# A change to a kernel

A Trainium2 kernel in Tile. Each change is traced through the code before it is run; then its result is given, and at the end why.

## The inputs

From the reference program:

~~~python
kernel_name = 'mk_seq_preln_d1_jaxref_r8_f338ad'
_drawn_inputs = setup_inputs
def setup_inputs(seed: int=0):
    np.random.seed(seed)
    _w = jnp.asarray
    def _L0_attn_setup():
        import jax, jax.numpy as jnp
        import numpy as np
        B, S, E, H, D = (4, 256, 128, 16, 64)
        def _large_negative_number(dtype):
            return jnp.asarray(-0.7 * jnp.finfo(dtype).max, dtype=dtype)
        key = jax.random.key(seed)
        k1, k2, k3 = jax.random.split(key, 3)
        x = jax.random.normal(k1, (B, S, E), dtype=jnp.float32)
        qkv_w = jax.random.normal(k2, (E, H, 3 * D), dtype=jnp.float32) * (1.0 / np.sqrt(E))
        qkv_b = jnp.zeros((H, 3 * D), dtype=jnp.float32)
        out_w = jax.random.normal(k3, (H, D, E), dtype=jnp.float32) * (1.0 / np.sqrt(H * D))
        out_b = jnp.zeros((E,), dtype=jnp.float32)
        return {'x': x, 'qkv_w': qkv_w, 'qkv_b': qkv_b, 'out_w': out_w, 'out_b': out_b}
    _L0_attn_in = _L0_attn_setup()
    def _L0_ffn_setup():
        import jax, jax.numpy as jnp
        import numpy as np
        TOP_K = 2
        def _ffn(x, gw, uw, dw):
            return jax.nn.silu(x @ gw.T) * (x @ uw.T) @ dw.T
        key = jax.random.key(seed)
        ks = jax.random.split(key, 8)
        w = lambda k, shape: jax.random.normal(k, shape, jnp.float32) * 0.02
        return dict(x=jax.random.normal(ks[0], (4, 256, 128), jnp.float32), gate_w=w(ks[1], (8, 128)), expert_gate=w(ks[2], (8, 352, 128)), expert_up=w(ks[3], (8, 352, 128)), expert_down=w(ks[4], (8, 128, 352)), shared_gate=w(ks[5], (352, 128)), shared_up=w(ks[6], (352, 128)), shared_down=w(ks[7], (128, 352)))
    _L0_ffn_in = _L0_ffn_setup()
    _d = {'L0_attn_x': _L0_attn_in['x'], 'L0_attn_qkv_w': _L0_attn_in['qkv_w'], 'L0_attn_qkv_b': _L0_attn_in['qkv_b'], 'L0_attn_out_w': _L0_attn_in['out_w'], 'L0_attn_out_b': _L0_attn_in['out_b'], 'L0_ffn_gate_w': _L0_ffn_in['gate_w'], 'L0_ffn_expert_gate': _L0_ffn_in['expert_gate'], 'L0_ffn_expert_up': _L0_ffn_in['expert_up'], 'L0_ffn_expert_down': _L0_ffn_in['expert_down'], 'L0_ffn_shared_gate': _L0_ffn_in['shared_gate'], 'L0_ffn_shared_up': _L0_ffn_in['shared_up'], 'L0_ffn_shared_down': _L0_ffn_in['shared_down']}
    _x0 = _d['L0_attn_x']
    _d['L0_attn_x'] = jax.random.normal(jax.random.fold_in(jax.random.key(seed), 1), (1, 2048, 128), dtype=_x0.dtype)
    del _x0
    return _d
def setup_inputs(seed=0):
    import zlib
    import numpy as np
    out = dict(_drawn_inputs(seed))
    spreads = {'L0_attn_qkv_b': (0.0, 0.1), 'L0_attn_out_b': (0.0, 0.1)}
    factors = {'L0_ffn_gate_w': 8.0,
     'L0_ffn_expert_gate': 8.0,
     'L0_ffn_expert_up': 8.0,
     'L0_ffn_expert_down': 8.0,
     'L0_ffn_shared_gate': 5.962,
     'L0_ffn_shared_up': 5.923,
     'L0_ffn_shared_down': 5.963}
    for name, (base, spread) in spreads.items():
        noise = np.random.default_rng([zlib.crc32(name.encode()), seed]).standard_normal(out[name].shape)
        drawn = base * np.exp(spread * noise) if base else spread * noise
        out[name] = jnp.asarray(drawn.astype(out[name].dtype))
    for name, factor in factors.items():
        out[name] = (out[name] * factor).astype(out[name].dtype)
    return out
~~~

## The kernel

This version passes the check below.

~~~python
from contextlib import ExitStack
import concourse.bass as bass
import concourse.tile as tile
from concourse import mybir
from concourse._compat import with_exitstack
from concourse.bass import ts
from concourse.masks import make_identity
F32 = mybir.dt.float32
F32R = mybir.dt.float32r
BF16 = mybir.dt.bfloat16
AF = mybir.ActivationFunctionType
ALU = mybir.AluOpType
AX = mybir.AxisListType
P = 128
W = 512
F32_MAX = 3.4028234663852886e38
MASKED = -0.7 * F32_MAX
LN_EPS = 1e-5
@with_exitstack
def attention_then_moe(
    ctx: ExitStack,
    tc: tile.TileContext,
    x: bass.AP,
    qkv_w: bass.AP,
    qk_b: bass.AP,
    v_b: bass.AP,
    out_w: bass.AP,
    out_b: bass.AP,
    gate_w: bass.AP,
    w_gate: bass.AP,
    w_up: bass.AP,
    w_down: bass.AP,
    out: bass.AP,
):
    nc = tc.nc
    _, S, E = x.shape
    _, _, H, D = qkv_w.shape
    F, NX, _ = w_down.shape
    NE = NX - 1
    NT = S // P
    NP = H // 2
    NG = S // W
    NB = W // P
    SCALE = 1.0 / D**0.5
    FCH = [(f0, min(P, F - f0)) for f0 in range(0, F, P)]
    NFC = len(FCH)
    x2 = x.rearrange("b (t p) e -> p (b t) e", p=P)
    out2 = out.rearrange("b (t p) e -> p (b t) e", p=P)
    const = ctx.enter_context(tc.tile_pool(name="const", bufs=1))
    small = ctx.enter_context(tc.tile_pool(name="small", bufs=3))
    xr = const.tile([P, NT, E], F32, name="xr")
    for g in range(NG):
        nc.sync.dma_start(xr[:, ts(g, NB), :], x2[:, ts(g, NB), :])
    bqk = const.tile([P, 2, NP], F32, name="bqk")
    wo = const.tile([P, NP, E], F32, name="wo")
    gwT = const.tile([E, NE], F32, name="gwT")
    bvT = const.tile([P, NP], F32, name="bvT")
    ob = const.tile([P, E], F32, name="ob")
    nc.scalar.preload_act_table_set("natural_log_exp_and_others")
    ident = const.tile([P, P], F32, name="ident")
    make_identity(nc, ident)
    ones = const.tile([P, D], F32, name="ones")
    nc.vector.memset(ones, 1.0)
    mask = const.tile([P, W], F32, name="mask")
    nc.gpsimd.memset(mask, 0.0)
    nc.gpsimd.affine_select(
        out=mask[:, W - P :],
        in_=mask[:, W - P :],
        compare_op=ALU.is_ge,
        fill=MASKED,
        base=0,
        pattern=[[-1, P]],
        channel_multiplier=1,
    )
    enum = const.tile([P, NB, NE], F32, name="enum")
    for e in range(NE):
        nc.gpsimd.memset(enum[:, :, e : e + 1], float(e - NE))
    comb = const.tile([P, NT, NE], F32, name="comb")
    psum = ctx.enter_context(tc.tile_pool(name="psum", bufs=2, space=bass.MemoryType.PSUM))
    def bank(name):
        return psum.tile([P, W], F32, tag="m", name=name)
    def layernorm(g, tag, norm):
        stats = small.tile([P, NB, 6], F32, tag="stats", name=f"stats_{tag}{g}")
        mv = small.tile([P, NB, 2], F32, tag="mv", name=f"mv_{tag}{g}")
        for t in range(NB):
            nc.vector.bn_stats(stats[:, t, :], xr[:, NB * g + t, :])
        for t in range(NB):
            nc.vector.bn_aggr(mv[:, t, :], stats[:, t, :])
        ve = small.tile([P, NB], F32, tag="ve", name=f"ve_{tag}{g}")
        nc.vector.tensor_scalar_add(ve, mv[:, :, 1], LN_EPS)
        rstd = small.tile([P, NB], F32, tag="rstd", name=f"rstd_{tag}{g}")
        nc.scalar.activation(rstd, ve, AF.Ln)
        nc.scalar.activation(rstd, rstd, AF.Exp, scale=-0.5)
        fix = small.tile([P, NB], F32, tag="fix", name=f"fix_{tag}{g}")
        nc.vector.tensor_mul(fix, rstd, rstd)
        nc.vector.tensor_mul(fix, fix, ve)
        nc.vector.tensor_scalar(fix, fix, -0.5, 1.5, ALU.mult, ALU.add)
        nc.vector.tensor_mul(rstd, rstd, fix)
        xn = norm.tile([P, NB, E], F32, tag="aT", name=f"xn_{tag}{g}", bufs=3)
        for t in range(NB):
            nc.vector.tensor_scalar(
                xn[:, t, :],
                xr[:, NB * g + t, :],
                mv[:, t, 0:1],
                rstd[:, t : t + 1],
                ALU.subtract,
                ALU.mult,
            )
        return xn
    def transposed(g, xn, tag):
        pt = bank(f"pt_{tag}{g}")
        for t in range(NB):
            nc.tensor.transpose(pt[:, ts(t, P)], xn[:, t, :], ident)
        return pt
    def route(g, zT):
        def t8(tag):
            return small.tile([P, NB, NE], F32, tag=tag, name=f"{tag}_{g}")
        def t1(tag):
            return small.tile([P, NB], F32, tag=tag, name=f"{tag}_{g}")
        def wide(t):
            return t.unsqueeze(2).to_broadcast([P, NB, NE])
        pr = bank(f"pr_{g}")
        for t in range(NB):
            nc.tensor.matmul(
                pr[:, ts(t, NE)], zT[:, ts(NB * g + t, P)], gwT, start=True, stop=True
            )
        lg = t8("lg")
        nc.vector.tensor_copy(lg.rearrange("p t e -> p (t e)"), pr[:, : NB * NE])
        def first_best(logits, k):
            best = t1(f"best{k}")
            nc.vector.tensor_reduce(best, logits, AX.X, ALU.max)
            eq = t8(f"eq{k}")
            nc.vector.tensor_tensor(eq, logits, wide(best), ALU.is_equal)
            nc.vector.tensor_mul(eq, eq, enum)
            low = t1(f"low{k}")
            nc.vector.tensor_reduce(low, eq, AX.X, ALU.min)
            hot = t8(f"hot{k}")
            nc.vector.tensor_tensor(hot, enum, wide(low), ALU.is_equal)
            return best, hot
        best, hot1 = first_best(lg, 1)
        rest = t8("rest")
        nc.vector.scalar_tensor_tensor(rest, hot1, -0.9 * F32_MAX, lg, ALU.mult, ALU.add)
        _, hot2 = first_best(rest, 2)
        nc.vector.tensor_add(hot1, hot1, hot2)
        pe = t8("pe")
        nc.vector.tensor_sub(pe, lg, wide(best))
        nc.scalar.activation(pe, pe, AF.Exp)
        tot = t1("tot")
        nc.vector.tensor_reduce(tot, pe, AX.X, ALU.add)
        nc.vector.reciprocal(tot, tot)
        nc.vector.tensor_mul(pe, pe, wide(tot))
        nc.vector.tensor_mul(pe, pe, hot1)
        top = t1("top")
        nc.vector.tensor_reduce(top, pe, AX.X, ALU.add)
        nc.vector.tensor_scalar_add(top, top, 1e-20)
        nc.vector.reciprocal(top, top)
        nc.vector.tensor_mul(comb[:, ts(g, NB), :], pe, wide(top))
    at = ExitStack()
    pool = at.enter_context(tc.tile_pool(name="attn", bufs=2))
    psp = at.enter_context(tc.tile_pool(name="psp", bufs=2, space=bass.MemoryType.PSUM))
    once = at.enter_context(tc.tile_pool(name="once", bufs=1))
    QD = 4
    raws, whls = {}, {}
    def load_w(q):
        raws[q] = pool.tile([E, 3, QD, D], F32, tag="wq", name=f"wq_{q}")
        nc.scalar.dma_start(raws[q], qkv_w[:, :, ts(q, QD), :])
    def split_w(q, engs):
        raw = raws.pop(q)
        t = pool.tile([E, 2, 3, QD, D], F32R, tag="whl", name=f"whl_{q}")
        engs[0](t[:, 0], raw)
        engs[1](t[:, 1], raw, t[:, 0].bitcast(F32))
        whls[q] = t
    load_w(0)
    nc.scalar.dma_start(bqk, qk_b)
    load_w(1)
    nc.sync.dma_start(wo, out_w.rearrange("(j two) d e -> (two d) j e", two=2))
    nc.sync.dma_start(bvT, v_b)
    nc.sync.dma_start(ob, out_b.partition_broadcast(P))
    nc.sync.dma_start(gwT, gate_w)
    xh = once.tile([E, S], F32R, name="xh")
    xl = once.tile([E, S], F32R, name="xl")
    Q = 32
    negs = []
    for r in range(2):
        neg = once.tile([P, NB, Q + 1], F32, name=f"neg{r}")
        nc.vector.memset(neg, 0.0)
        negs.append(neg)
    NK = 2 * NG - 1
    kts = []
    for r in range(NK):
        kt = once.tile([P, 4, W], F32R, name=f"kt{r}")
        for sl in (1, 3):
            nc.scalar.activation(
                kt[D : D + 1, sl, :], mask[D : D + 1, :], AF.Exp, scale=0.0
            )
        kts.append(kt)
    steps = [(j, g) for j in range(NP) for g in range(NG)]
    qts, vts = {}, {}
    made, maxed = set(), set()
    def kt_of(j, g):
        return kts[(j * NG + g) % NK]
    act = nc.scalar.activation
    up, dn = slice(0, D), slice(D, 2 * D)
    def qk_parts(s, which):
        j, g = steps[s]
        held = {}
        def low(dst, rows, hi):
            nc.vector.scalar_tensor_tensor(
                dst,
                held["pq"][rows],
                bqk[rows, which, j : j + 1],
                hi.bitcast(F32),
                ALU.add,
                ALU.subtract,
            )
        def high(dst, rows):
            act(dst, held["pq"][rows], AF.Identity, bias=bqk[rows, which, j : j + 1])
        def first():
            w = whls[2 * j // QD]
            hs = slice(2 * j % QD, 2 * j % QD + 2)
            cols = ts(g, W)
            pq = held["pq"] = bank(f"pq_{s}_{which}")
            nc.tensor.matmul(pq, w[:, 0, which, hs, :], xh[:, cols], start=True, stop=False)
            nc.tensor.matmul(pq, w[:, 0, which, hs, :], xl[:, cols], start=False, stop=False)
            nc.tensor.matmul(pq, w[:, 1, which, hs, :], xh[:, cols], start=False, stop=True)
            if which == 0:
                qts[s] = pool.tile([P, 4, W], F32R, tag="qt", name=f"qt_{s}", bufs=4)
            t = held["t"] = qts[s] if which == 0 else kt_of(j, g)
            high(t[up, 0, :], up)
            low(t[dn, 0, :] if which == 0 else t[up, 1, :], up, t[up, 0, :])
        def second():
            t = held["t"]
            high(t[dn, 2, :], dn)
            low(t[up, 2, :] if which == 0 else t[up, 3, :], dn, t[dn, 2, :])
        def third():
            t = held["t"]
            if which == 0:
                high(t[up, 1, :], up)
                high(t[up, 3, :], dn)
            else:
                high(t[dn, 0, :], up)
                high(t[up, 2, :], dn)
            made.add((s, which))
        return [(first, 571, 663), (second, 571, 663), (third, 1142, 0)]
    def v_parts(q, g):
        def half(i):
            if i == 0:
                vts[q, g] = pool.tile([P, NB, QD * D], F32, tag="vt", name=f"vt_{q}_{g}", bufs=6)
            vt, w = vts[q, g], whls[q]
            pv = bank(f"pv_{q}_{g}_{i}").rearrange("p (t c) -> p t c", t=2)
            for t in range(2):
                tok = ts(NB * g + 2 * i + t, P)
                nc.tensor.matmul(pv[:, t, :], xh[:, tok], w[:, 0, 2], start=True, stop=False)
                nc.tensor.matmul(pv[:, t, :], xh[:, tok], w[:, 1, 2], start=False, stop=False)
                nc.tensor.matmul(pv[:, t, :], xl[:, tok], w[:, 0, 2], start=False, stop=True)
            nc.scalar.copy(vt[:, 2 * i : 2 * i + 2, :], pv)
            made.add((q, g, i))
        return [(lambda i=i: half(i), 478, 0) for i in range(2)]
    mxs = {}
    def max_unit(s, b, c):
        j, g = steps[s]
        if (b, c) == (0, 0):
            mxs[s] = small.tile([P, 2, NB, NG], F32, tag="mx", name=f"mx_{s}")
        mx = mxs[s]
        last = c == g
        cw = (b + 1) * P if last else W
        for h in range(2):
            rows = slice(h * D, (h + 1) * D)
            sc = psp.tile([P, W], F32, tag="sm", name=f"sm_{s}_{b}_{c}_{h}")
            nc.tensor.matmul(
                sc[:, :cw],
                qts[s][rows, 2 * h, ts(b, P)],
                kt_of(j, c)[rows, 2 * h, :cw],
                start=True,
                stop=True,
            )
            m = mx[:, h, b, c : c + 1]
            if last:
                junk = pool.tile([P, W], BF16, tag="junk", name=f"junk_{s}_{b}_{h}")
                nc.vector.tensor_tensor_reduce(
                    out=junk[:, :cw],
                    in0=sc[:, :cw],
                    in1=mask[:, W - cw :],
                    scale=1.0,
                    scalar=-F32_MAX,
                    op0=ALU.add,
                    op1=ALU.max,
                    accum_out=m,
                )
            else:
                nc.vector.tensor_reduce(m, sc, AX.X, ALU.max)
    def max_parts(s):
        j, g = steps[s]
        def done():
            neg = negs[s % 2]
            nc.vector.tensor_reduce(
                neg[:, :, 0 : Q + 1 : Q],
                mxs.pop(s)[:, :, :, : g + 1].rearrange("p h b c -> p b h c"),
                AX.X,
                ALU.max,
                negate=True,
            )
        def turn():
            neg = negs[s % 2]
            pm = bank(f"pm_{s}")
            for b in range(NB):
                nc.tensor.transpose(pm[: Q + 1, ts(b, P)], neg[:, b, :], ident)
            for h in range(2):
                nc.scalar.copy(qts[s][D : D + 1, 2 * h + 1, :], pm[Q * h : Q * h + 1, :])
            maxed.add(s)
        return [(done, 0, 100), (turn, 956, 0)]
    accs, probs, avs = {}, {}, {}
    def order_of(g):
        return [NB * g + t for t in range(NB)] + list(range(NB * g))
    def scores(s, i):
        j, g = steps[s]
        kb = order_of(g)[i]
        q0 = max(0, kb - NB * g) * P
        kt, kc = kt_of(j, kb // NB), ts(kb % NB, P)
        qt = qts[s]
        p = pool.tile(
            [P, 2, W], F32, tag="acc" if i == 0 else "p", name=f"p_{s}_{i}", bufs=2 if i == 0 else 4
        )
        for h in range(2):
            st = psp.tile([P, W], F32, tag="st", name=f"st_{s}_{i}_{h}")
            nc.tensor.matmul(
                st[:, q0:], kt[:, 2 * h, kc], qt[:, 2 * h, q0:], start=True, stop=False
            )
            nc.tensor.matmul(
                st[:, q0:],
                kt[: D + 1, 2 * h + 1, kc],
                qt[: D + 1, 2 * h + 1, q0:],
                start=False,
                stop=True,
            )
            nc.scalar.activation(p[:, h, q0:], st[:, q0:], AF.Exp, scale=SCALE)
        if kb >= NB * g:
            d = p[:, :, q0 : q0 + P]
            nc.gpsimd.affine_select(
                out=d,
                in_=d,
                compare_op=ALU.is_ge,
                fill=0.0,
                base=0,
                pattern=[[0, 2], [1, P]],
                channel_multiplier=-1,
            )
        probs[s, i] = p
        if i == 0:
            accs[s] = p
    def times_v(s, i):
        j, g = steps[s]
        kb = order_of(g)[i]
        n = len(order_of(g))
        q0 = max(0, kb - NB * g) * P
        if i == 0:
            avs[s] = psp.tile([P, W], F32, tag="av", name=f"av_{s}")
        av, p = avs[s], probs.pop((s, i))
        vt = vts[2 * j // QD, kb // NB]
        for h in range(2):
            c0 = (2 * j % QD + h) * D
            nc.tensor.matmul(
                av[h * D : (h + 1) * D, q0:],
                vt[:, kb % NB, c0 : c0 + D],
                p[:, h, q0:],
                start=(i == 0),
                stop=(i == n - 1),
            )
        if i > 0:
            acc = accs[s]
            nc.gpsimd.tensor_add(acc[:, 0, q0:], acc[:, 0, q0:], p[:, 0, q0:])
            eng = nc.gpsimd if i % 2 and i < n - 2 else nc.vector
            eng.tensor_add(acc[:, 1, q0:], acc[:, 1, q0:], p[:, 1, q0:])
    def end_parts(s):
        j, g = steps[s]
        held = {}
        def total():
            acc = accs.pop(s)
            bc = held["bc"] = bank(f"bc_{s}")
            for h in range(2):
                nc.tensor.matmul(
                    bc[h * D : (h + 1) * D, :], ones, acc[:, h, :], start=True, stop=True
                )
            r = held["r"] = pool.tile([P, W], F32, tag="aT", name=f"r_{s}", bufs=3)
            act(r, bc, AF.Ln)
            act(r, r, AF.Exp, scale=-1.0)
        def divide():
            bc, r = held["bc"], held["r"]
            u = pool.tile([P, W], F32, tag="u", name=f"u_{s}", bufs=1)
            nc.vector.tensor_mul(u, bc, r)
            nc.vector.scalar_tensor_tensor(u, u, 2.0, r, ALU.subtract, ALU.mult)
            aT = held["aT"] = pool.tile([P, W], F32, tag="aT", name=f"aT_{s}", bufs=3)
            nc.vector.scalar_tensor_tensor(aT, avs.pop(s), -1.0, u, ALU.mult, ALU.mult)
        def project():
            aT = held["aT"]
            po = bank(f"po_{s}")
            for b in range(NB):
                nc.tensor.matmul(
                    po[:, ts(b, P)], aT[:, ts(b, P)], wo[:, j, :], start=True, stop=True
                )
            nc.vector.tensor_add(
                xr[:, ts(g, NB), :], xr[:, ts(g, NB), :], po.rearrange("p (b e) -> p b e", b=NB)
            )
        return [(total, 998, 0), (divide, 0, 1850), (project, 0, 602)]
    def tokens(g):
        xn = layernorm(g, "a", pool)
        pt = transposed(g, xn, "a")
        nc.scalar.copy(xh[:, ts(g, W)], pt)
        nc.vector.tensor_sub(xl[:, ts(g, W)], pt, xh[:, ts(g, W)].bitcast(F32))
    def bias():
        pb = bank("pb")
        for j in range(NP):
            if j % 4 == 0:
                bvw = pool.tile([P, 4, P], F32, tag="aT", name=f"bvw_{j}", bufs=3)
                nc.vector.tensor_copy(bvw, bvT[:, j : j + 4].unsqueeze(2).to_broadcast([P, 4, P]))
            nc.tensor.matmul(
                pb[:, :E], bvw[:, j % 4, :], wo[:, j, :], start=(j == 0), stop=(j == NP - 1)
            )
        nc.vector.tensor_add(ob, ob, pb[:, :E])
        for g in range(NG):
            nc.gpsimd.tensor_add(
                xr[:, ts(g, NB), :], xr[:, ts(g, NB), :], ob.unsqueeze(1).to_broadcast([P, NB, E])
            )
    def at_once(parts):
        for f, _, _ in parts:
            f()
    slots = [(s, i) for s, (j, g) in enumerate(steps) for i in range(NB * (g + 1))]
    LAG = 2
    first = {}
    for t, (s, i) in enumerate(slots):
        first.setdefault(s, t)
    LEAD = 18.0
    units = [(s, b, c) for s, (j, g) in enumerate(steps) for b in range(NB) for c in range(g + 1)]
    unit_slot, k, done_m, done_s = {}, 0, 0.0, 0.0
    unit_at = {}
    for t in range(-1, len(slots)):
        lead = 2.5 if t < 0 else min(LEAD, 8 + 0.5 * t)
        while k < len(units):
            s, b, c = units[k]
            w = (b + 1) / NB if c == steps[s][1] else 1.0
            if done_m + w > done_s + lead + 1e-6:
                break
            done_m += w
            unit_slot[units[k]] = t
            unit_at.setdefault(t, []).append(units[k])
            k += 1
        if t >= 0:
            i = slots[t][1]
            done_s += (NB - i) / NB if i < NB else 1.0
    assert k == len(units)
    work = []
    def plan(t, parts):
        work.append((t, len(work), parts))
    for s, (j, g) in enumerate(steps):
        t0 = min(unit_slot[s, 0, 0], first[s])
        tl = unit_slot[s, NB - 1, g]
        if t0 >= 0 and (j, g) not in ((0, 0), (0, 1)):
            plan(t0 - 4, [*qk_parts(s, 0), *qk_parts(s, 1)])
        if tl >= 0:
            plan(tl + 1, max_parts(s))
        if 2 * j % QD == 0 and (j, g) not in ((0, 0), (0, 1)):
            plan(first[s] - 5 if g < 2 else max(first[s] - 8, first[s - g] + 3), v_parts(2 * j // QD, g))
        plan(first[s] + NB * (g + 1) - 1 + LAG + 1, end_parts(s))
    for q in range(1, H // QD):
        t = first[NG * (q - 1) * QD // 2]
        engs = (nc.gpsimd.tensor_copy, nc.gpsimd.tensor_sub)
        plan(t + 8, [(lambda q=q: split_w(q, engs), 0, 0)])
        if q + 1 < H // QD:
            plan(t + 9, [(lambda q=q: load_w(q + 1), 0, 0)])
    for g in range(2, NG):
        plan(-99, [(lambda g=g: tokens(g), 478, 3000)])
    plan(2, [(bias, 0, 1200)])
    work.sort(key=lambda w: (w[0], w[1]))
    tokens(0)
    split_w(0, (nc.scalar.copy, nc.vector.tensor_sub))
    at_once(qk_parts(0, 0) + qk_parts(0, 1))
    for u in unit_at.get(-1, []):
        max_unit(*u)
    at_once(max_parts(0))
    at_once(v_parts(0, 0))
    tokens(1)
    at_once(qk_parts(1, 0) + qk_parts(1, 1))
    at_once(v_parts(0, 1))
    A_ROOM, V_ROOM = 1200, 1500
    queue = []
    def run_next():
        f, ca, cv = queue.pop(0)
        f()
        return ca, cv
    def ensure(ready):
        while not ready():
            if not queue:
                queue.extend(work.pop(0)[2])
            run_next()
    for t in range(len(slots) + LAG + 12):
        if t < len(slots):
            s, i = slots[t]
            ensure(lambda: s in maxed)
            scores(s, i)
        a_room, v_room = A_ROOM, V_ROOM
        for u in unit_at.get(t, []):
            ensure(lambda: (u[0], 0) in made and (u[0], 1) in made)
            max_unit(*u)
        while work and work[0][0] <= t:
            queue.extend(work.pop(0)[2])
        while queue:
            _, ca, cv = queue[0]
            if (ca > a_room or cv > v_room) and (a_room, v_room) != (A_ROOM, V_ROOM):
                break
            run_next()
            a_room, v_room = a_room - ca, v_room - cv
        if 0 <= t - LAG < len(slots):
            s, i = slots[t - LAG]
            j, g = steps[s]
            ensure(lambda: (2 * j // QD, order_of(g)[i] // NB, 1) in made)
            times_v(s, i)
    assert not work and not queue
    at.close()
    ffn = ctx.enter_context(tc.tile_pool(name="ffn", bufs=2))
    psf = ctx.enter_context(tc.tile_pool(name="psf", bufs=2, space=bass.MemoryType.PSUM))
    wst = ctx.enter_context(tc.tile_pool(name="wst", bufs=2))
    zT = ffn.tile([E, S], F32, name="zT", bufs=1)
    zh = ffn.tile([E, S], F32R, name="zh", bufs=1)
    zl = ffn.tile([E, S], F32R, name="zl", bufs=1)
    for g in range(NG):
        xn = layernorm(g, "m", ffn)
        pt = transposed(g, xn, "m")
        cols = ts(g, W)
        nc.scalar.copy(zT[:, cols], pt)
        nc.scalar.copy(zh[:, cols], pt)
        nc.vector.tensor_sub(zl[:, cols], pt, zh[:, cols].bitcast(F32))
        route(g, zT)
    def weights(e):
        raw = wst.tile([E, 2, F], F32, tag="raw", name=f"raw_{e}")
        nc.sync.dma_start(raw[:, 0, :], w_gate[:, e, :])
        nc.sync.dma_start(raw[:, 1, :], w_up[:, e, :])
        wd = wst.tile([P, NFC, E], F32, tag="wd", name=f"wd_{e}")
        for c, (f0, fn) in enumerate(FCH):
            nc.sync.dma_start(wd[:fn, c, :], w_down[f0 : f0 + fn, e, :])
        eh = wst.tile([E, 2, F], F32R, tag="eh", name=f"eh_{e}")
        el = wst.tile([E, 2, F], F32R, tag="el", name=f"el_{e}")
        nc.gpsimd.tensor_copy(eh, raw)
        nc.gpsimd.tensor_sub(el, raw, eh.bitcast(F32))
        return eh, el, wd
    def hidden(g, e, eh, el):
        h = ffn.tile([P, NFC, W], F32, tag="h", name=f"h_{g}_{e}")
        cols = ts(g, W)
        for c, (f0, fn) in enumerate(FCH):
            pgu = []
            for k in range(2):
                pk = psf.tile([P, W], F32, tag=f"pgu{k}", name=f"pgu{k}_{g}_{e}_{c}")
                wgh, wgl = eh[:, k, f0 : f0 + fn], el[:, k, f0 : f0 + fn]
                nc.tensor.matmul(pk[:fn], wgh, zh[:, cols], start=True, stop=False)
                nc.tensor.matmul(pk[:fn], wgh, zl[:, cols], start=False, stop=False)
                nc.tensor.matmul(pk[:fn], wgl, zh[:, cols], start=False, stop=True)
                pgu.append(pk)
            sg = ffn.tile([P, W], F32, tag="sg", name=f"sg_{g}_{e}_{c}", bufs=3)
            nc.scalar.activation(sg[:fn], pgu[0][:fn], AF.Silu)
            nc.vector.tensor_mul(h[:fn, c, :], sg[:fn], pgu[1][:fn])
        return h
    def down(g, e, h, wd):
        py = psf.tile([P, NB, E], F32, tag="py", name=f"py_{g}_{e}")
        for t in range(NB):
            for c, (f0, fn) in enumerate(FCH):
                nc.tensor.matmul(
                    py[:, t, :],
                    h[:fn, c, ts(t, P)],
                    wd[:fn, c, :],
                    start=(c == 0),
                    stop=(c == NFC - 1),
                )
        if e == NE:
            nc.vector.tensor_add(xr[:, ts(g, NB), :], xr[:, ts(g, NB), :], py)
        else:
            for t in range(NB):
                b = NB * g + t
                nc.vector.scalar_tensor_tensor(
                    xr[:, b, :], py[:, t, :], comb[:, b, e : e + 1], xr[:, b, :], ALU.mult, ALU.add
                )
    experts = [NE, *range(NE)]
    order = [(e, g) for e in experts for g in range(NG)]
    held = None
    ws = {experts[0]: weights(experts[0])}
    for n, (e, g) in enumerate([*order, (None, None)]):
        now = None
        if e is not None:
            if g == 0:
                k = experts.index(e)
                if k + 1 < NX:
                    ws[experts[k + 1]] = weights(experts[k + 1])
            eh, el, wd = ws[e]
            now = (g, e, hidden(g, e, eh, el), wd)
        if held is not None:
            down(*held)
            if held[1] == experts[-1]:
                hg = held[0]
                nc.sync.dma_start(out2[:, ts(hg, NB), :], xr[:, ts(hg, NB), :])
        held = now
def _laid_out(a):
    import numpy as _np
    E, H, D3 = a["L0_attn_qkv_w"].shape
    D = D3 // 3
    b = a["L0_attn_qkv_b"].reshape(H // 2, 2, 3, D)
    def with_shared(experts, shared):
        return _np.concatenate([a[experts], a[shared][None]])
    return {
        "x": a["L0_attn_x"],
        "qkv_w": a["L0_attn_qkv_w"].reshape(E, H, 3, D).transpose(0, 2, 1, 3),
        "qk_b": b[:, :, :2].transpose(1, 3, 2, 0).reshape(2 * D, 2, H // 2),
        "v_b": b[:, :, 2].transpose(1, 2, 0).reshape(2 * D, H // 2),
        "out_w": a["L0_attn_out_w"],
        "out_b": a["L0_attn_out_b"],
        "gate_w": a["L0_ffn_gate_w"].transpose(1, 0),
        "w_gate": with_shared("L0_ffn_expert_gate", "L0_ffn_shared_gate").transpose(2, 0, 1),
        "w_up": with_shared("L0_ffn_expert_up", "L0_ffn_shared_up").transpose(2, 0, 1),
        "w_down": with_shared("L0_ffn_expert_down", "L0_ffn_shared_down").transpose(2, 0, 1),
    }
_OUTS = [((1, 2048, 128), "float32")]
def kernel(**inputs):
    import numpy as _np
    import concourse.bacc as _bacc
    import concourse.tile as _tile
    from concourse import mybir as _mybir
    from concourse.bass_utils import run_bass_kernel_spmd as _run
    nc = _bacc.Bacc("TRN2", target_bir_lowering=False, num_devices=1)
    arrays, args = {}, []
    for name, a in _laid_out({k: _np.asarray(v) for k, v in inputs.items()}).items():
        a = _np.ascontiguousarray(a)
        arrays[f"in_{name}_dram"] = a
        args.append(
            nc.dram_tensor(
                f"in_{name}_dram", a.shape, _mybir.dt.from_np(a.dtype), kind="ExternalInput"
            ).ap()
        )
    for i, (shape, dtype) in enumerate(_OUTS):
        dt = _mybir.dt.from_np(_np.dtype(dtype))
        args.append(nc.dram_tensor(f"out_{i}_dram", shape, dt, kind="ExternalOutput").ap())
    with _tile.TileContext(nc) as tc:
        attention_then_moe(tc, *args)
    r = _run(nc, [arrays], core_ids=[0])
    got = tuple(r.results[0][f"out_{i}_dram"] for i in range(len(_OUTS)))
    return got[0]
~~~

## The check

Each version is built for the chip and then run in the instruction-level simulator with its race detector on. The run must end, and the outputs must be finite and agree with the reference within bounds. A version can fail by a data race, a semaphore race, a deadlock, NaN or inf, wrong values, a read of memory that it has not written, or a refusal by the build. The simulator fills memory that was never written with NaN and refuses most reads of bytes that still belong to an earlier tile. Tile gives a tile its slot at its first write; tiles of one tag take their slots in the order in which the code first writes them, while other ready work may be reordered; a deadlock over slots is found when the kernel is built.

## Change 1, to the kernel above

~~~diff
--- before.py
+++ after.py
@@ -162,17 +162,18 @@
     QD = 4
     raws, whls = {}, {}
     def load_w(q):
-        raws[q] = pool.tile([E, 3, QD, D], F32, tag="wq", name=f"wq_{q}")
+        raws[q] = pool.tile([E, 3, QD, D], F32, tag="wq", name=f"wq_{q}", bufs=1)
         nc.scalar.dma_start(raws[q], qkv_w[:, :, ts(q, QD), :])
     def split_w(q, engs):
         raw = raws.pop(q)
         t = pool.tile([E, 2, 3, QD, D], F32R, tag="whl", name=f"whl_{q}")
-        engs[0](t[:, 0], raw)
-        engs[1](t[:, 1], raw, t[:, 0].bitcast(F32))
         whls[q] = t
+        return [lambda i=i: piece(raw, t, i, engs) for i in range(3)]
+    def piece(raw, t, i, engs):
+        engs[0](t[:, 0, i], raw[:, i])
+        engs[1](t[:, 1, i], raw[:, i], t[:, 0, i].bitcast(F32))
     load_w(0)
     nc.scalar.dma_start(bqk, qk_b)
-    load_w(1)
     nc.sync.dma_start(wo, out_w.rearrange("(j two) d e -> (two d) j e", two=2))
     nc.sync.dma_start(bvT, v_b)
     nc.sync.dma_start(ob, out_b.partition_broadcast(P))
@@ -311,7 +312,7 @@
         return [(done, 0, 100), (turn, 956, 0)]
     accs, probs, avs = {}, {}, {}
     def order_of(g):
-        return [NB * g + t for t in range(NB)] + list(range(NB * g))
+        return [k for t in range(NB) for k in (NB * g + t, *range(t * g, (t + 1) * g))]
     def scores(s, i):
         j, g = steps[s]
         kb = order_of(g)[i]
@@ -319,7 +320,7 @@
         kt, kc = kt_of(j, kb // NB), ts(kb % NB, P)
         qt = qts[s]
         p = pool.tile(
-            [P, 2, W], F32, tag="acc" if i == 0 else "p", name=f"p_{s}_{i}", bufs=2 if i == 0 else 4
+            [P, 2, W], F32, tag="acc" if i == 0 else "p", name=f"p_{s}_{i}", bufs=3 if i == 0 else 5
         )
         for h in range(2):
             st = psp.tile([P, W], F32, tag="st", name=f"st_{s}_{i}_{h}")
@@ -355,7 +356,7 @@
         q0 = max(0, kb - NB * g) * P
         if i == 0:
             avs[s] = psp.tile([P, W], F32, tag="av", name=f"av_{s}")
-        av, p = avs[s], probs.pop((s, i))
+        av, p = avs[s], probs[s, i]
         vt = vts[2 * j // QD, kb // NB]
         for h in range(2):
             c0 = (2 * j % QD + h) * D
@@ -366,11 +367,21 @@
                 start=(i == 0),
                 stop=(i == n - 1),
             )
+    def add_up(s, i):
+        g = steps[s][1]
+        q0 = max(0, order_of(g)[i] - NB * g) * P
+        p = probs.pop((s, i))
         if i > 0:
             acc = accs[s]
-            nc.gpsimd.tensor_add(acc[:, 0, q0:], acc[:, 0, q0:], p[:, 0, q0:])
-            eng = nc.gpsimd if i % 2 and i < n - 2 else nc.vector
-            eng.tensor_add(acc[:, 1, q0:], acc[:, 1, q0:], p[:, 1, q0:])
+            af, pf = (x.rearrange("p h q -> p (h q)") for x in (acc, p))
+            cut = W + CUT
+            for eng, a0, a1 in (
+                (nc.gpsimd, q0, W),
+                (nc.gpsimd, W + q0, max(W + q0, cut)),
+                (nc.vector, max(W + q0, cut), 2 * W),
+            ):
+                if a0 < a1:
+                    eng.tensor_add(af[:, a0:a1], af[:, a0:a1], pf[:, a0:a1])
     def end_parts(s):
         j, g = steps[s]
         held = {}
@@ -426,9 +437,14 @@
             f()
     slots = [(s, i) for s, (j, g) in enumerate(steps) for i in range(NB * (g + 1))]
     LAG = 2
+    CUT = 128
     first = {}
     for t, (s, i) in enumerate(slots):
         first.setdefault(s, t)
+    def share(s, i):
+        g = steps[s][1]
+        d = order_of(g)[i] - NB * g
+        return (NB - d) / NB if d >= 0 else 1.0
     LEAD = 18.0
     units = [(s, b, c) for s, (j, g) in enumerate(steps) for b in range(NB) for c in range(g + 1)]
     unit_slot, k, done_m, done_s = {}, 0, 0.0, 0.0
@@ -445,9 +461,13 @@
             unit_at.setdefault(t, []).append(units[k])
             k += 1
         if t >= 0:
-            i = slots[t][1]
-            done_s += (NB - i) / NB if i < NB else 1.0
+            done_s += share(*slots[t])
     assert k == len(units)
+    pieces = {}
+    def split_part(q, i):
+        if i == 0:
+            pieces[q] = split_w(q, (nc.gpsimd.tensor_copy, nc.gpsimd.tensor_sub))
+        pieces[q][i]()
     work = []
     def plan(t, parts):
         work.append((t, len(work), parts))
@@ -460,19 +480,21 @@
             plan(tl + 1, max_parts(s))
         if 2 * j % QD == 0 and (j, g) not in ((0, 0), (0, 1)):
             plan(first[s] - 5 if g < 2 else max(first[s] - 8, first[s - g] + 3), v_parts(2 * j // QD, g))
-        plan(first[s] + NB * (g + 1) - 1 + LAG + 1, end_parts(s))
+        plan(first[s] + NB * (g + 1) - 1 + LAG + 2, end_parts(s))
     for q in range(1, H // QD):
         t = first[NG * (q - 1) * QD // 2]
-        engs = (nc.gpsimd.tensor_copy, nc.gpsimd.tensor_sub)
-        plan(t + 8, [(lambda q=q: split_w(q, engs), 0, 0)])
+        for i in range(3):
+            plan(t + 26 + 4 * i, [(lambda q=q, i=i: split_part(q, i), 0, 0)])
         if q + 1 < H // QD:
-            plan(t + 9, [(lambda q=q: load_w(q + 1), 0, 0)])
+            plan(t + 36, [(lambda q=q: load_w(q + 1), 0, 0)])
     for g in range(2, NG):
         plan(-99, [(lambda g=g: tokens(g), 478, 3000)])
     plan(2, [(bias, 0, 1200)])
     work.sort(key=lambda w: (w[0], w[1]))
     tokens(0)
-    split_w(0, (nc.scalar.copy, nc.vector.tensor_sub))
+    for f in split_w(0, (nc.scalar.copy, nc.vector.tensor_sub)):
+        f()
+    load_w(1)
     at_once(qk_parts(0, 0) + qk_parts(0, 1))
     for u in unit_at.get(-1, []):
         max_unit(*u)
@@ -514,6 +536,8 @@
             j, g = steps[s]
             ensure(lambda: (2 * j // QD, order_of(g)[i] // NB, 1) in made)
             times_v(s, i)
+        if 0 <= t - LAG - 1 < len(slots):
+            add_up(*slots[t - LAG - 1])
     assert not work and not queue
     at.close()
     ffn = ctx.enter_context(tc.tile_pool(name="ffn", bufs=2))
@@ -584,7 +608,7 @@
     for n, (e, g) in enumerate([*order, (None, None)]):
         now = None
         if e is not None:
-            if g == 0:
+            if g == 1:
                 k = experts.index(e)
                 if k + 1 < NX:
                     ws[experts[k + 1]] = weights(experts[k + 1])
@@ -635,7 +659,7 @@
     for i, (shape, dtype) in enumerate(_OUTS):
         dt = _mybir.dt.from_np(_np.dtype(dtype))
         args.append(nc.dram_tensor(f"out_{i}_dram", shape, dt, kind="ExternalOutput").ap())
-    with _tile.TileContext(nc) as tc:
+    with _tile.TileContext(nc, linearize=True) as tc:
         attention_then_moe(tc, *args)
     r = _run(nc, [arrays], core_ids=[0])
     got = tuple(r.results[0][f"out_{i}_dram"] for i in range(len(_OUTS)))
~~~

### Trace

1. The diff in order.
- `wq` drops to one buffer. `split_w` returns three pieces instead of issuing two instructions. `load_w(1)` leaves the early DMA list.
- `order_of` interleaves diagonal and full key blocks.
- `acc` goes to 3 buffers and `p` to 5.
- `times_v` no longer pops `probs`. The sums move to `add_up`, cut at column `W + CUT` of a flattened view.
- `share` replaces the inline weight. `split_part` appears. `end_parts` moves one slot later, and splits and loads move to t+26/30/34 and t+36.
- `load_w(1)` follows the first split. `add_up` runs for slot t-3.
- FFN weights are prefetched at g == 1.
- `linearize=True` is set, so slots are judged here against program order.

2. `wq`, one slot. Prelude: `load_w(0)`, then all three pieces of `split_w(0)`, then `load_w(1)`, so every reader of raw 0 is issued before raw 1 is written. For q=1, with t=0, the pieces run at 26, 30 and 34 and `load_w(2)` at 36. The queue is FIFO and zero-cost items never jump it. For q=2, t=80: pieces at 106, 110, 114 and load at 116. At q=3 the guard `q + 1 < H // QD` is false, so nothing more loads. The pieces cover i = 0, 1, 2 of both halves of `t`, with q, k and v all written. First use of whl 1 is `qk_parts` for j=2, planned near slot 56, after 34. `whl` has two slots; q=2 at 106 displaces q=0, whose last readers (j=1, g=3 queries and keys, and the early v parts) were planned by about 40. Closed.

3. `order_of`. g=0: 0,1,2,3. g=1: 4,0,5,1,6,2,7,3. g=3: 12,0,1,2,13,3,4,5,14,6,7,8,15,9,10,11. Each block appears once, n = 4(g+1). Index 0 is always `NB*g`, so q0=0 and the `start` matmul covers all 512 columns of `av`. The two heads write partitions 0-63 and 64-127, different quadrants, so neither `first_mm` clears the other's bits (the Trainium skill's PSUM page, zero region per bank × quadrant). Diagonal detection in `scores` uses kb, not i.

4. `add_up` ranges. q0=0: gpsimd 0-512, gpsimd 512-640, vector 640-1024. q0=128: gpsimd 128-512, second empty (640 to 640), vector 640-1024. q0=384: gpsimd 384-512, vector 896-1024. Each column is added once, and only columns that `scores` wrote are read. All operands are SBUF fp32, legal for gpsimd. `CUT` is bound before the first call. The gpsimd adds work partition by partition, so no other core's partitions are read.

5. Does `add_up` spoil a value still needed? `acc` is the i=0 tile. `times_v(s,0)` is issued at first+2; the first add into it, i=1, at first+4. The last add is at loop first+n+2; `end_parts` is planned at first+n-1+4 = first+n+3. Could `ensure` pull it early? It pops `work` only when the queue is empty and the item is missing; key/query parts are planned 4 slots before need and maxima before `first[s]`, so only already-due items are flushed. `total` sees the full sum.

6. `p` slots: when `scores(t)` writes, t-1, t-2 and t-3 are still unread by `add_up`: four live, five slots. `acc`: s needs s-3's `total` issued; the tightest case spans a whole g=1 or g=2 step. Both fit.

7. `av` has two slots and its release moved one slot later. Does `divide` come before the second-next step writes? Worst case: step g=3 ends, next j starts at T. `times_v` for g=1 first writes at loop T+6. The queue is empty at T: the v parts planned at T-5 and T-1 fit their rooms. At T come six parts for g=3: T first+second (1142 of 1200), T+1 third, T+2 first+second, T+3 third. `total` (998 > 58) waits to T+4; `divide` (1850 > 1500) waits to T+5, where full room lets it run. The queue precedes `times_v`, and T+5 < T+6. For j even, the v part at T+4 is behind `divide`. At startup s=0 ends at 7; its divide comes by 11, while s=2 writes `av` at 14. No cycle.

8. Changed shares and the score lead. g=3 of a j needs done_s ≥ 2.5 for its first unit: T+4, parts at T. Its `kt` slot replaces (j-1, 0), whose last score was before T. Its `qt` replaces (j-1,3), also finished. For the next j's g=2: 26 shares are reached at T+31, so parts are at T+27, after the old g=2 ended at T+24. Startup: s=1 maxima end at 1, s=2 at 10, s=3 at 20, against first slots 4, 12, 24.

9. `vt`, six slots: (q,2) replaces (q-1,0), planned at T+4; the last `times_v` of q-1 is at T+1. (q,3) comes at T+16. `mx` has at most three live. `bank` users run in FIFO order; a `bc` or `pq` held across a slot has no more than one companion.

10. SBUF in bytes per partition.
- const: 8192+64+4096+32+32+512+512+256+2048+128+512 = 16384.
- small: 1296×3 = 3888.
- attn: 3072+12288+32768+24576+2048+12288+20480+6144+2048 = 115712.
- once: 16384+1056+57344 = 74784.

Total 210768. The SBUF page of the Trainium skill gives about 208 KiB usable, 212992. Rounding small tiles to 32 bytes adds about 464, leaving roughly 1.7 KB. It fits, narrowly. PSUM stays at 2+2+2+2 banks.

11. FFN. `wst` has two slots. At (e,1), `weights(e+1)` displaces e-1, whose last reader `down(e-1, 3)` was issued in iteration (e,0). In program order the slot is free. The last load precedes its use by three groups. `h`, two slots: n is written while n-1 is held and n-2 is already consumed. `pgu0`, `pgu1`, `py` and `m` use 8 banks.

12. The tail: the loop reaches len+13, the last adds run at len+2 and the last `end_parts` at len+3, so the asserts hold. The riskiest access is the `av` write at T+6, closed by `divide` at T+5 under the room arithmetic; next is the narrow SBUF total. No fault was found, so a clean run is the forecast.

Verdict before the run: it passes the check (chance of passing: 87 in 100).

### Result

The version passed the check.

## Why change 1 passed

A near version deadlocked:

~~~text
DeadlockException: Deadlock detected!
Tile wq_1_109 (needed by I-110, InstDMACopy from kernel.py::166) is waiting for a slot of tag 'wq' of pool 'attn' (bufs=1); all of that tag's slots are held by wq_0_106.
If the tiles on a line above must be live at the same time, raise bufs= for their tag or give some of them another tag.
  line 662, in kernel: with _tile.TileContext(nc, linearize=True) as tc:
~~~

From that version to this one:

~~~diff
--- before.py
+++ after.py
@@ -175,5 +175,4 @@
     load_w(0)
     nc.scalar.dma_start(bqk, qk_b)
-    load_w(1)
     nc.sync.dma_start(wo, out_w.rearrange("(j two) d e -> (two d) j e", two=2))
     nc.sync.dma_start(bvT, v_b)
@@ -496,4 +495,5 @@
     for f in split_w(0, (nc.scalar.copy, nc.vector.tensor_sub)):
         f()
+    load_w(1)
     at_once(qk_parts(0, 0) + qk_parts(0, 1))
     for u in unit_at.get(-1, []):
@@ -609,5 +609,5 @@
         now = None
         if e is not None:
-            if g == 0:
+            if g == 1:
                 k = experts.index(e)
                 if k + 1 < NX:
~~~

The place that the near version's message points at is the single `wq` slot. `load_w` now asks for `bufs=1`, and raw 0 is released only after the three pieces of `split_w(0, ...)` have read it. This version issues `load_w(0)`, then `tokens(0)`, then all three pieces, and only then `load_w(1)`. Later loads keep the same order: pieces at `t + 26 + 4 * i` (26, 30, 34), the load at `t + 36`.

The near version placed `load_w(1)` straight after the `bqk` load, before any piece existed. Its message has `wq_1_109` waiting for tag `wq` with `wq_0_106` holding the only slot. The readers that would free it stand later in the code, and the context is built with `linearize=True`. Likely those readers could not be moved ahead of the waiting copy; the message does not name them.

The near version also differs in one later line: it issued the FFN `weights(e+1)` at `g == 0`, before `down(e-1, 3)` had been issued. The message names only `wq`, so this pair does not show what that line alone would do.

The kernel before the change also loaded raw 1 early, but there `wq` took the pool's two buffers, and the context was not linearized.

The deciding rule, from the message and the code: a tile of a one-slot tag can be written only after the earlier tile's last reader, and here that reader must be issued first. Tile found the near version's cycle while building, so no program reached a chip.

The trace in hindsight. The forecast was right. Step 2 decided it: "every reader of raw 0 is issued before raw 1 is written", with pieces at 26, 30, 34 and the load at 36, then 106, 110, 114 and 116.

No step states a falsehood.

The recount agrees on the sums: 16384 + 3888 + 115712 + 74784 = 210768 bytes, about 2,000 under about 212,800, or about 1,600 after 464 of rounding. It also agrees on `divide` at T+5 before the `av` write at T+6.

The pass settles the narrow space doubt of step 10 and the slot doubts of steps 6 to 9 for the build. Step 12 named `av` as the riskiest access; the near run shows `wq` was at least as fragile. Steps 2 to 11 take `linearize=True` as program order, a guess from its name that the message fits.

To carry over. When a change cuts a tag to one buffer in a kernel built with `linearize=True`, check for every pair of successive tiles of that tag that the last reader of the first is issued before the write of the second, prelude included.
